# A change to a kernel

A Trainium2 kernel in raw Bass. Each change is traced through the code before it is run; then its result is given, and at the end why.

## The inputs

From the reference program:

~~~python
kernel_name = 'mk_decoder_preln_d1_seqx_r4_0c82c5'
~~~

The reference program's inputs, by name, type and shape:

~~~text
x: float32 [16, 128, 256]
ctx_1024: float32 [16, 128, 256]
mask_1x1xSxS2_bk0: bool [1, 1, 128, 128]
L0_attn_W_Q: float32 [16, 64, 256]
L0_attn_b_Q: float32 [16, 64]
L0_attn_W_K: float32 [16, 64, 256]
L0_attn_b_K: float32 [16, 64]
L0_attn_W_V: float32 [16, 64, 256]
L0_attn_b_V: float32 [16, 64]
L0_attn_W_O: float32 [16, 256, 64]
L0_attn_b_O: float32 [256]
L0_xattn_Wq: float32 [256, 256]
L0_xattn_bq: float32 [256]
L0_xattn_Wk: float32 [256, 256]
L0_xattn_bk: float32 [256]
L0_xattn_Wv: float32 [256, 256]
L0_xattn_bv: float32 [256]
L0_xattn_Wo: float32 [256, 256]
L0_xattn_bo: float32 [256]
L0_ffn_gate_w: float32 [8, 256]
L0_ffn_gate_b: float32 [8]
L0_ffn_rms_w: float32 [8]
L0_ffn_w1: float32 [8, 256, 512]
L0_ffn_b1: float32 [8, 512]
L0_ffn_w2: float32 [8, 512, 256]
L0_ffn_b2: float32 [8, 256]
~~~

## The kernel

This version passes the check below. Parts that the changes do not touch are left out, as marked.

~~~python
from collections import namedtuple
from contextlib import ExitStack
import concourse.bass as bass
from concourse import mybir
F32 = mybir.dt.float32
F32R = mybir.dt.float32r
U8 = mybir.dt.uint8
ALU = mybir.AluOpType
ACT = mybir.ActivationFunctionType
AX = mybir.AxisListType
P = 128
D = 256
KD = D // P
GROUPS = 4
TILES = 4
GT = TILES * P
QUADS = 16
PERIOD = QUADS
# ... lines 19 to 21 left out
EXPERTS, HID = 8, 512
MCH = EXPERTS * HID // P
PIECE = 512
N1, N2 = 16, 4
# ... lines 26 to 32 left out
Count = namedtuple("Count", "credit per")
def nth(count, ph, g, i):
    return count.credit + GROUPS * sum(count.per[:ph]) + g * count.per[ph] + i + 1
# ... lines 36 to 38 left out
OUT_F1 = Count(1, (16, 8, 0))
PART = Count(0, (16, 0, 0))
SPLIT = Count(0, (16, 2, 0))
SPLIT_F2 = Count(2, (16, 2, 0))
SLOT_F2 = Count(2, (16, 16, 0))
SLOT_F4 = Count(4, (16, 16, 0))
QK = Count(0, (16, 4, 0))
QK_F1 = Count(1, (16, 4, 0))
KHALF = Count(0, (8, 0, 0))
VJ = Count(0, (16, 2, 0))
VJ_F1 = Count(1, (16, 2, 0))
OPROJ = Count(2, (8, 2, 0))
GRP = Count(0, (1, 1, 1))
GRP_F1 = Count(1, (1, 1, 1))
CTX = Count(0, (0, 1, 0))
# ... lines 54 to 60 stand in the diff
def build(nc, x, ctxT, mask, pieces, gateT, biases, rows, out):
    with ExitStack() as ctx:
        def sb(name, shape, dt):
            return ctx.enter_context(nc.sbuf_tensor(name, shape, dt))
        def bank(name):
            return ctx.enter_context(nc.psum_tensor(name, [P, 512], F32))
        def sem(name):
            return ctx.enter_context(nc.semaphore(name))
        arena = sb("arena", [P, MCH * 2 * PIECE], F32R)
        work = (N1 + N2) * 2 * PIECE
        def piece(i, lo, k, a, b):
            at = i * 2 * PIECE + lo * PIECE + k * 256
            return arena[:, at + a:at + b]
        def region(cols):
            nonlocal work
            at = work
            work += cols
            return arena[:, at:at + cols]
        V = region(4096).rearrange("p (r t h s c) -> p r t h s c", r=2, t=TILES, h=4, s=2)
        K = region(4096).rearrange("p (r s b h c) -> p r s b h c", r=2, s=2, b=TILES, h=2)
        Q = region(2048).rearrange("p (r s c) -> p r s c", r=2, s=2)
        AT = region(2048).rearrange("p (r s c) -> p r s c", r=2, s=2)
        assert work == MCH * 2 * PIECE
        V2 = [arena[:, at:at + 4096].rearrange("p (s t u c) -> p s t u c", s=2, t=TILES, u=8)
              for at in (0, (N1 + N2) * 2 * PIECE)]
        KEYS = (N1 + N2) * 2 * PIECE + 4096
        KP = arena[:, KEYS:KEYS + 2048].rearrange("p (r s c) -> p r s c", r=2, s=2)
        KS = arena[0:96, 4096:12288].rearrange("p (r u h t) -> p r u h t", r=2, u=4, h=2)
        QS = arena[0:96, 12288:16384].rearrange("p (r u t) -> p r u t", r=2, u=4)
        PT = sb("PT", [P, 2, 2, 512], F32R)
# ... lines 91 to 96 stand in the diff
        xn = sb("xn", [P, TILES, D], F32)
        craw = sb("craw", [P, KD * GT], F32)
        yo = craw[:, :].rearrange("p (t d) -> p t d", t=TILES)
        wst = sb("wst", [P, 4, PIECE], F32)
        ident = sb("ident", [P, P], F32)
        bias = sb("bias", [P, NBIAS], F32)
        rowc = sb("rowc", [P, 2 * D + 2 * EXPERTS], F32)
        b2sum = sb("b2sum", [P, D], F32)
        gst = sb("gst", [P, KD * EXPERTS], F32)
# ... lines 106 to 124 left out
        A0, A1, S0, S1, T, O, Y0, Y1 = (bank(n) for n in ("A0", "A1", "S0", "S1", "T", "O", "Y0", "Y1"))
        S, Y = (S0, S1), (Y0, Y1)
# ... lines 127 to 162 left out
        oproj = sem("oproj")
        qk_ps = sem("qk_ps")
        qk_hi = sem("qk_hi")
        qk_lo = sem("qk_lo")
# ... lines 167 to 172 stand in the diff
        c_hi = sem("c_hi")
        c_lo = sem("c_lo")
        y_read = sem("y_read")
        x_ready = sem("x_ready")
# ... lines 177 to 180 left out
        ln_x = sem("ln_x")
# ... lines 182 to 208 left out
        V1 = ({9: (0, BOTH), 10: (1, BOTH)},
              {12: (0, (0,)), 13: (0, (1,)), 14: (1, (0,)), 15: (1, (1,))})
        XT1 = ((3, 4), (2, 3))
        ALL = tuple(range(TILES))
# ... lines 213 to 222 stand in the diff
                q = v - SCORES[ph]
                return [(q,)] if 0 <= q < QUADS else []
            if name in ("qk", "v"):
                if ph == 0:
                    j = v - XT_AT - 1
# ... lines 228 to 238 stand in the diff
                    return [(q // 2, (2 * (q % 2), 2 * (q % 2) + 1))] if 0 <= q < QUADS else []
                return {8: [(0, (0, 1))], 9: [(0, (2, 3))], 16: [(1, (0, 1))],
                        17: [(1, (2, 3))]}.get(q, [])
            if name in ("residual", "bias"):
                at = QUADS - 1 if ph == 0 else RESIDUAL1[g == GROUPS - 1]
                if name == "residual":
                    return [()] if v - SCORES[ph] == at else []
# ... lines 246 to 251 stand in the diff
            if name == "aggr":
                return [()] if v == AGGR1[ahead] else []
            if name in ("xt0", "xt1"):
                k = int(name[2])
                return [()] if v == (XT1[g > 0][k] if ph == 1 else XT_AT + k) else []
            if name in ("xt0_out", "xt1_out"):
                return steps(name[:3], ph, g, v - (ph == 1 and g > 0))
            if name == "ctx":
                return [(g + 1, v - 11)] if ph == 1 and g + 1 < GROUPS and 11 <= v < 15 else []
            raise ValueError(name)
        def run(order, does, ph, g, earlier, slots=PERIOD, later=()):
            for n in range(slots):
                kind = earlier[0][0] if earlier and n < TURN else min(ph, 1)
                if ph == 0 and opening(g) and n < SCORES[0]:
                    kind = -1
                for name, what, lags in order[kind]:
                    for p, gg, v in [(*e, n + (i + 1) * PERIOD) for i, e in reversed([*enumerate(earlier)])] \
                            + [(ph, g, n)] + [(*e, n - PERIOD) for e in later]:
                        if p < 2 or name in ("stats", "aggr", "norm", "xt0", "xt1"):
                            for args in steps(what, p, gg, v, lags[min(p, 1)]):
                                does[name](p, gg, *args)
# ... lines 273 to 281 stand in the diff
                    later=((1, g + 1) if g + 1 < GROUPS else (2, 0),))
            run(order, does, 2, 0, ((1, GROUPS - 1), (1, GROUPS - 2)), DRAIN)
        DRAIN = 20
# ... lines 285 to 289 left out
        def bank1(g, i):
            return (A0, A1)[(i + (g == 0)) % 2]
        def v2_raw(g, job):
            return bank1(g, 4 + job)[:, :].rearrange("p (u h c) -> p u h c", h=2, c=DH2)
# ... lines 294 to 312 left out
        def bank_qk(ph, g, job):
            if ph == 0:
                return {1: S1, 3: Y1}.get(job, A0) if opening(g) else A0
            return bank1(g, job)
# ... lines 317 to 333 stand in the diff
            (("xt1", "xt1_out", (0, 0)), ("qk", "qk_out", (0, 0)), ("v", "v_out", (0, 0)),
# ... lines 335 to 344 stand in the diff
             ("aggr", "aggr", (0, 0)), ("norm", "norm", (0, 0)), ("residual", "residual", (4, 6))),
            (("xt1", "xt1_out", (0, 0)), ("qk", "qk_out", (0, 0)), ("v", "v_out", (0, 0)),
             ("stats", "stats", (0, 0)), ("aggr", "aggr", (0, 0)), ("norm", "norm", (0, 0)),
             ("xt0", "xt0_out", (0, 0))))
        POOL_ORDER = (
            (("normalise", "quad", (1, 2)), ("out_hi", "quad", (3, 5)), ("out_low", "quad", (3, 6)),
             ("bias", "bias", (4, 6)), ("aggr", "aggr", (0, 0)),
             ("ctx", "ctx", (0, 0))),
            (("normalise", "quad", (1, 2)), ("out_hi", "quad", (3, 5)), ("out_low", "quad", (3, 6)),
             ("bias", "bias", (4, 6)), ("aggr", "aggr", (0, 0)),
             ("ctx", "ctx", (0, 0))),
            (("aggr", "aggr", (0, 0)),))
        block = ctx.enter_context(nc.Block())
        @block.sync
        def _(sp):
# ... lines 360 to 374 left out
            def experts(g):
                for j in range(4):
# ... lines 377 to 380 left out
                    sp.dma_start(wst[:, j, :], pieces[N1 + N2 + g * 4 + j]).then_inc(w_in[j], 16)
            def stack_free(g, r):
                if opening(g):
                    sp.wait_ge(k_zero, 2 * r + 2)
                    if r:
                        sp.wait_ge(oproj, nth(OPROJ, 0, GROUPS - 1, CHUNKS1 - 1))
                    else:
                        sp.wait_ge(qk_ps, nth(QK, 0, GROUPS - 1, 15))
                else:
                    sp.wait_ge(scores_ps, nth(SLOT, 1, g, 8 * r + 7 - QUADS))
            def stack_keys(g, r):
                sp.wait_ge(qk_lo, nth(QK_F1, 1, g, CROSS.index((r, 1))))
# ... lines 393 to 403 left out
            def stack_queries(g, r):
                sp.wait_ge(qk_lo, nth(QK_F1, 1, g, CROSS.index((r, 0))))
# ... lines 406 to 423 left out
            with sp.Fori(0, GROUPS) as g:
                sp.wait_ge(fin, g + 1)
                sp.dma_start(out[g], yo).then_inc(out_dma, 16)
            sp.wait_ge(out_dma, GROUPS * 16)
        @block.tensor
        def _(pe):
            def three(acc, lhs, rhs, first=True, last=True, shared=False):
                for i, (a, b) in enumerate(((0, 0), (0, 1), (1, 0))):
# ... lines 432 to 463 stand in the diff
                               [src[:, s, k, :] for s in (0, 1)], k == 0, k == KD - 1)
                if 1 in halves:
                    mm.then_inc(qk_ps, 1)
            def project_v(ph, g, job, halves):
                if ph == 0:
# ... lines 469 to 476 stand in the diff
                        bank_free(g, 4 + job)
                    pe.wait_ge(c_lo, nth(CTX, 1, g, 0))
                    i, src, bank = N1 + 2, CT[g % 2], bank1(g, 4 + job)
                    tiles = [(2 * job + h, h * D) for h in halves]
                weight_ready(pe, w_order(i) - 1)
                for t, to in tiles:
                    for k in range(KD):
                        mm = three(bank[:, to:to + D],
                                   [src[:, s, k, t * P:(t + 1) * P] for s in (0, 1)],
                                   [piece(i, s, k, 0, D) for s in (0, 1)],
                                   k == 0, k == KD - 1)
                if 1 in halves:
                    mm.then_inc(v_ps, 1)
            def scores(ph, g, n):
                c = n // 2
                if ph == 0 and n % 2 == 0:
                    pe.wait_ge(qk_lo, nth(QK_F1, ph, g, 2 * c + 1))
# ... lines 494 to 503 left out
                for j in range(2):
                    b = 2 * (n % 2) + j
                    acc, at = S[n % 2][:, 256 * j:256 * (j + 1)], slice(b * P, (b + 1) * P)
                    if ph == 0:
                        r = c % 2
                        mm = three(acc, [Q[:, r, s, at] for s in (0, 1)],
                                   [K[:, r, s, b, :, :].rearrange("p h c -> p (h c)") for s in (0, 1)])
                    else:
                        r, u = c // 4, c % 4
                        mm = pe.matmul(acc.rearrange("p (h c) -> p h c", h=2), QS[:, r, u, at],
                                       KS[:, r, u, :, at], start=False, stop=True, skip_group_check=True)
                mm.then_inc(scores_ps, 1)
            def transpose_probs(ph, g, n):
                pe.wait_ge(normed, nth(SLOT, ph, g, n))
                pe.wait_ge(pt_lo, nth(SLOT_F1, ph, g, n - 1))
                if ph == 0 and opening(g) and n == 0:
                    pe.wait_ge(v_lo, nth(VJ_F1, ph, g, 2))
                for u in range(4):
                    mm = pe.transpose(T[:, u * P:(u + 1) * P], probs[:, n % 4, u * P:(u + 1) * P],
                                      ident[:, :])
                mm.then_inc(pt_ps, 1)
            def probs_v(ph, g, n):
# ... lines 526 to 529 left out
                if ph == 0:
                    cp = c // 2
                    if n % 4 < 2:
                        pe.wait_ge(v_lo, nth(VJ_F1, ph, g, 4 * cp + 2 * (n % 2) + 1))
                    for u in range(4):
# ... lines 535 to 539 left out
                        mm = pe.matmul(O[0:DH1, u * P:(u + 1) * P], v4[:, 0, :],
                                       PT[:, n % 2, 1, u * P:(u + 1) * P], start=False, stop=True,
                                       skip_group_check=True)
                else:
                    if n < 2:
                        pe.wait_ge(v_lo, nth(VJ_F1, ph, g, n))
                    for u in range(4):
                        b, h = 2 * (n % 2) + u // 2, u % 2
                        mm = three(O[0:32, b * P:(b + 1) * P],
# ... lines 549 to 551 left out
                mm.then_inc(pv_ps, 1)
            def project_out(ph, g, c, tiles):
                chunks = CHUNKS1 if ph == 0 else 2
                if ph == 0:
                    pe.wait_ge(o_lo, nth(SPLIT_F2, ph, g, 2 * c + tiles[0] // 2))
# ... lines 557 to 565 left out
                for t in tiles:
                    mm = three(Y[t // 2][:, (t % 2) * D:(t % 2 + 1) * D],
                               [AT[:, c % 2, s, t * P:(t + 1) * P] for s in (0, 1)],
                               [piece(i, s, k, 0, D) for s in (0, 1)],
                               c == 0 and t % 2 == 0, c == chunks - 1, True)
                if tiles[-1] == TILES - 1:
                    mm.then_inc(oproj, 1)
            def transpose_tokens(ph, g, banks, free, halves=range(KD)):
                pe.wait_ge(ln_x, nth(GRP, ph, g, 0))
                for k in halves:
                    if free[k]:
                        pe.wait_ge(*free[k])
                    for t in range(TILES):
# ... lines 579 to 584 stand in the diff
                elif ph == 1 and g > 0:
                    free = ((v_lo, nth(VJ_F1, 1, g - 1, g > 1)), (qk_lo, nth(QK_F1, 1, g, 0)))
                else:
                    free = ((v_lo, nth(VJ_F1, ph, g, -1)), (qk_lo, nth(QK_F1, ph, g, -1)))
                transpose_tokens(ph, g, (A1, A0), free, (k,))
            def keep_busy(count):
                for _ in range(count):
                    pe.matmul(S0[:, :].rearrange("p (u c) -> p u c", u=4), ones[:, :],
                              ones[:, :].unsqueeze(1).to_broadcast([P, 4, P]), start=True, stop=True)
            def sum_b2(ph, g, n):
                if ph == 0 and opening(g) and n == 5:
                    pe.wait_ge(b2_split, 2)
                    for i in range(2):
                        mm = pe.matmul(Y0[:, 0:D], ones[0:EXPERTS, :], b2half[:, i, :], start=i == 0, stop=i == 1)
                    mm.then_inc(b2_ps, 1)
            pe.wait_ge(warm, 1)
            keep_busy(20)
            pe.wait_ge(ready, 2)
            attentions(pe, PE_ORDER, {
# ... lines 604 to 615 stand in the diff
                                                      m * 2 * PIECE + s * PIECE + (k + 1) * P]
                                                for s in (0, 1)],
                               [XT[:, s, k, :] for s in (0, 1)], k == 0, k == KD - 1)
                mm.then_inc(f1_ps, 1)
            def down(g, m):
# ... lines 621 to 623 left out
                for t in range(TILES):
                    mm = three(Y[t // 2][:, (t % 2) * D:(t % 2 + 1) * D],
                               [PT[:, m % 2, s, t * P:(t + 1) * P] for s in (0, 1)],
                               [piece(m, s, 1, 0, D) for s in (0, 1)],
# ... lines 628 to 634 stand in the diff
                                       XT[:, s, k, t * P:(t + 1) * P],
                                       gate[:, k, :, :].rearrange("p s e -> p (s e)"),
                                       start=i == 0, stop=i == 3)
                mm.then_inc(lg_ps, 1)
            def experts(g):
                last = isinstance(g, int) and g == GROUPS - 1
                for m in range(MCH + 2):
                    if m == MCH - 1 and not last:
# ... lines 643 to 649 left out
            with pe.Fori(0, GROUPS - 1) as g:
                experts(g)
            experts(GROUPS - 1)
        @block.scalar
        def _(act):
            act.dma_start(bias[:, :], biases).then_inc(b_in, 16)
            act.dma_start(rowc[:, :], rows[0:1, 0:2 * D + 2 * EXPERTS].to_broadcast(
                [P, 2 * D + 2 * EXPERTS])).then_inc(b_in, 16)
            at = 2 * D + 2 * EXPERTS
            act.dma_start(b2raw[:, :], rows[0:1, at:at + EXPERTS * D].rearrange("o (e d) -> (o e) d", e=EXPERTS)
                          ).then_inc(b2_in, 16)
            act.dma_start(msk[:, :], mask).then_inc(b_in, 16)
# ... lines 662 to 669 stand in the diff
                scale = (DH1 ** -0.5 if i < N1 and i % 4 == 0 else DH2 ** -0.5 if i == N1 else 1.0)
                act.activation(arena[:, i * 2 * PIECE:i * 2 * PIECE + PIECE], wst[:, j % 4, :], ACT.Copy,
                               scale=scale).then_inc(w_hi, 1)
            def qk_evac(ph, g, job):
                if ph == 0:
                    c, is_k, bank = job // 2, (job + 1) % 2, bank_qk(ph, g, job)
                else:
                    (c, is_k), bank = CROSS[job], bank1(g, job)
                if ph == 0 and job == 0 and opening(g):
                    act.wait_ge(ready_b, 2)
                    act.wait_ge(ready, 3)
                if ph == 1 and g > 0:
                    act.wait_ge(k_staged if is_k else q_staged, STAGED * (2 * g + c))
                act.wait_ge(qk_ps, nth(QK, ph, g, job))
                if not is_k:
                    col = (BQ1 if ph == 0 else BQ2) + c
                    last = act.activation(Q[:, c % 2, 0, :], bank[:, :], ACT.Identity,
                                          bias=bias[:, col:col + 1])
                elif ph == 0:
                    for h in range(2):
                        rows_ = slice(h * DH1, (h + 1) * DH1)
                        last = act.activation(K[rows_, c % 2, 0, :, h, :],
                                              bank[rows_, :].rearrange("p (b c) -> p b c", b=TILES),
                                              ACT.Identity, bias=bias[rows_, BK1 + c:BK1 + c + 1])
                        if h == 0:
                            last.then_inc(k_half, 1)
                else:
                    last = act.activation(KP[:, c, 0, :], bank[:, :], ACT.Identity,
                                          bias=bias[:, BK2 + c:BK2 + c + 1])
                last.then_inc(qk_hi, 1)
            def v_evac(ph, g, job):
                act.wait_ge(v_ps, nth(VJ, ph, g, job))
                if ph == 0:
# ... lines 703 to 705 left out
                    act.activation(V[:, cp % 2, t, :, 0, :], bank_v(g, job)[:, 0:256].rearrange("p (h c) -> p h c", h=4),
                                   ACT.Copy).then_inc(v_hi, 1)
                else:
# ... lines 709 to 712 left out
                    act.activation(v2(g, 0, job), v2_raw(g, job), ACT.Copy).then_inc(v_hi, 1)
            def xt_evac(ph, g, k):
                tokens_hi(ph, g, (A1, A0), (k,))
            def exp_probs(ph, g, n):
                act.wait_ge(maxed, nth(SLOT, ph, g, n))
                act.wait_ge(pt_ps, nth(SLOT_F4, ph, g, n - 4))
                for u in range(4):
                    last = act.activation(probs[:, n % 4, u * P:(u + 1) * P],
                                          S[n % 2][:, u * P:(u + 1) * P], ACT.Exp,
                                          bias=nm[:, n % 4, u:u + 1], accum_out=rsum[:, n % 4, u:u + 1])
                last.then_inc(exped, 1)
            def probs_hi(ph, g, n):
                act.wait_ge(pt_ps, nth(SLOT_F4, ph, g, n))
                act.wait_ge(pv_ps, nth(SLOT_F2, ph, g, n - 2))
                act.activation(PT[:, n % 2, 0, :], T[:, :], ACT.Copy).then_inc(pt_hi, 1)
            def out_first(ph, g, n):
                c = n // 2
                if ph == 0:
                    act.wait_ge(pv_ps, nth(SLOT_F2, ph, g, n))
                    act.activation(opart[DH1:P, :], O[DH1:P, :], ACT.Copy).then_inc(o_part, 1)
# ... lines 733 to 738 left out
            def expert_hi(m):
                at = m * 2 * PIECE
                act.wait_ge(w_in[m % 4], 16 * ((N1 + N2 + m) // 4 + 1))
                act.activation(arena[:, at:at + PIECE], wst[:, m % 4, :], ACT.Copy).then_inc(e_hi, 1)
            def weights(ph, g, n):
                if ph == 2 and DRAIN - LEAD <= n < DRAIN:
                    if n == DRAIN - LEAD:
                        act.wait_ge(pv_ps, nth(SLOT_F2, 1, GROUPS - 1, QUADS - 1))
                    expert_hi(n - DRAIN + LEAD)
                if ph == 0:
                    for i in weight_slots(g, n):
                        weight_hi(i)
                    if opening(g) and n == 6:
                        act.wait_ge(b2_ps, 1)
                        act.activation(b2sum[:, :], Y0[:, 0:D], ACT.Copy).then_inc(b2_sum, 1)
                    if opening(g) and n == 15:
                        act.activation(gate[:, :, 0, :], gst[:, :].rearrange("p (k e) -> p k e", k=KD),
# ... lines 756 to 761 stand in the diff
                last = isinstance(g, int) and g == GROUPS - 1
                for m in range(MCH):
                    act.wait_ge(f1_ps, nth(MSTEP, 2, g, m))
                    act.wait_ge(h_lo, nth(MSTEP_F4, 2, g, m - 4))
                    act.activation(probs[:, m % 4, :], H[m % 4][:, :], ACT.Gelu,
# ... lines 767 to 769 left out
                    act.activation(PT[:, m % 2, 0, :], probs[:, m % 4, :], ACT.Copy).then_inc(h_hi, 1)
                    if isinstance(g, int) and g == 0 and m + LEAD < MCH:
# ... lines 772 to 775 left out
                if not last:
# ... lines 777 to 782 left out
        def _(dve):
            def sub_lo(out_, src, hi, sem_):
                dve.tensor_tensor(out_, src, hi.bitcast(F32), ALU.subtract).then_inc(sem_, 1)
            def ln_stats(ph, g, t):
                tile_ = (g * TILES + t)
                dve.bn_stats(st[:, t, :], xs[:, tile_, :] if isinstance(tile_, int) else
                             xs[:, bass.ds(tile_, 1), :].rearrange("p a d -> p (a d)")
                             ).then_inc(ln_stat, 1)
            def ln_finish(ph, g):
                dve.wait_ge(ln_stat, nth(LNST, ph, g, TILES - 1))
                dve.sem_inc(dve_gate, 1)
                for t in range(TILES):
                    last = dve.bn_aggr(mv[:, t, :], st[:, t, :])
                last.then_inc(ln_aggr, 1)
                dve.wait_ge(ln_aggr, nth(GRP, ph, g, 0))
# ... lines 798 to 805 stand in the diff
                        xs[:, bass.ds(tile_, 1), :].rearrange("p a d -> p (a d)")
                    last = dve.tensor_scalar(xn[:, t, :], src, mv[:, t, 0:1], rstd[:, t:t + 1],
                                             ALU.subtract, ALU.mult)
                if tiles[-1] == TILES - 1:
# ... lines 810 to 819 stand in the diff
                at = i * 2 * PIECE
                dve.scalar_tensor_tensor(arena[:, at + PIECE:at + 2 * PIECE],
                                         wst[:, (w_order(i) - 1) % 4, :], scale,
                                         arena[:, at:at + PIECE].bitcast(F32), ALU.mult,
                                         ALU.subtract).then_inc(w_split, 1)
            def qk_low(ph, g, job):
                if ph == 0:
                    c, is_k, bank = job // 2, (job + 1) % 2, bank_qk(ph, g, job)
                else:
                    (c, is_k), bank = CROSS[job], bank1(g, job)
                if ph == 0 and is_k:
                    dve.wait_ge(k_half, nth(KHALF, ph, g, c))
                else:
                    dve.wait_ge(qk_hi, nth(QK, ph, g, job))
                if not is_k:
                    col = (BQ1 if ph == 0 else BQ2) + c
                    last = dve.scalar_tensor_tensor(Q[:, c % 2, 1, :], bank[:, :], bias[:, col:col + 1],
                                                    Q[:, c % 2, 0, :].bitcast(F32), ALU.add, ALU.subtract)
                elif ph == 0:
                    for h in range(2):
                        rows_ = slice(h * DH1, (h + 1) * DH1)
                        if h == 1:
                            dve.wait_ge(qk_hi, nth(QK, ph, g, job))
                        last = dve.scalar_tensor_tensor(
# ... lines 844 to 847 left out
                else:
                    last = dve.scalar_tensor_tensor(KP[:, c, 1, :], bank[:, :], bias[:, BK2 + c:BK2 + c + 1],
                                                    KP[:, c, 0, :].bitcast(F32), ALU.add, ALU.subtract)
                last.then_inc(qk_lo, 1)
            def v_low(ph, g, job):
                dve.wait_ge(v_hi, nth(VJ, ph, g, job))
# ... lines 854 to 859 left out
            def constants():
# ... lines 861 to 863 left out
                dve.tensor_copy(identr[:, :], ident[:, :]).then_inc(ready_v, 1)
# ... lines 865 to 876 left out
            def out_sum(ph, g, n):
                c = n // 2
                if ph == 0:
# ... lines 880 to 883 left out
                    for h in range(2):
                        last = dve.scalar_tensor_tensor(
# ... lines 886 to 888 left out
                    last.then_inc(o_sum, 1)
# ... lines 890 to 895 left out
            def add_residual(ph, g):
                dve.wait_ge(oproj, nth(OPROJ, ph, g, OPROJ.per[ph] - 1))
                for j in range(2):
                    at = g * TILES + 2 * j
                    dst = xs[:, bass.ds(at, 2), :] if not isinstance(at, int) else xs[:, at:at + 2, :]
                    last = dve.tensor_tensor(dst, Y[j][:, :].rearrange("p (t d) -> p t d", t=2), dst,
                                             ALU.add)
                last.then_inc(y_read, 1)
            def stats(ph, g, tiles):
                if ph == 0:
                    dve.wait_ge(x_in[not (isinstance(g, int) and g == 0)],
                                16 if isinstance(g, int) and g == 0 else (GROUPS - 1) * 16)
                else:
                    dve.wait_ge(x_ready, nth(GRP, ph - 1, g, 0))
# ... lines 910 to 912 left out
            def xt_low(ph, g, k):
                tokens_lo(ph, g, (A1, A0), (k,))
            def expert_lo(m):
                at = m * 2 * PIECE
                dve.wait_ge(e_hi, m + 1)
                sub_lo(arena[:, at + PIECE:at + 2 * PIECE], wst[:, m % 4, :], arena[:, at:at + PIECE],
                       e_split)
            def weights(ph, g, n):
# ... lines 921 to 925 left out
                if ph == 0 and opening(g):
                    if n == 12:
                        constants()
                    if n == 15:
                        dve.wait_ge(g_hi, 1)
                        sub_lo(gate[:, :, 1, :], gst[:, :].rearrange("p (k e) -> p k e", k=KD),
                               gate[:, :, 0, :], g_split)
# ... lines 933 to 939 stand in the diff
                    dve.wait_ge(lg_v, g * LGV + n)
                def l3(i):
                    return lg[:, i, :].rearrange("p (t e) -> p t e", t=TILES)
                def row(i):
                    return rowc[:, 2 * D + i * EXPERTS:2 * D + (i + 1) * EXPERTS].unsqueeze(1) \
                        .to_broadcast([P, TILES, EXPERTS])
                def col(i):
# ... lines 947 to 953 left out
                elif step == 1:
# ... lines 955 to 963 left out
                elif step == 4:
                    dve.wait_ge(lg_pow, g + 1)
                    dve.tensor_tensor(l3(1), l3(0), col(2), ALU.mult).then_inc(lg_v, 1)
# ... lines 967 to 972 left out
                elif step == 7:
                    after(7)
                    dve.tensor_tensor(l3(3), l3(2), col(3), ALU.subtract).then_inc(lg_v, 1)
# ... lines 976 to 990 left out
            def finish(g):
# ... lines 992 to 996 left out
                for j in range(2):
                    last = dve.tensor_tensor(yo[:, 2 * j:2 * j + 2, :],
                                             Y[j][:, :].rearrange("p (t d) -> p t d", t=2),
                                             b2sum[:, :].unsqueeze(1).to_broadcast([P, 2, D]), ALU.add)
                last.then_inc(y_read, 1)
                dve.wait_ge(y_read, nth(GRP_F1, 2, g, 0))
                dve.wait_ge(ng_done, g + 1)
                for t in range(TILES):
                    at = g * TILES + t
                    src = xs[:, at, :] if isinstance(at, int) else \
                        xs[:, bass.ds(at, 1), :].rearrange("p a d -> p (a d)")
                    last = dve.scalar_tensor_tensor(yo[:, t, :], yo[:, t, :], gs[:, 7, t:t + 1], src,
                                                    ALU.mult, ALU.add)
                last.then_inc(fin, 1)
            def experts(g):
                last = isinstance(g, int) and g == GROUPS - 1
                for m in range(MCH):
# ... lines 1014 to 1021 left out
                    if not last:
                        if 20 <= m < 24:
                            if m == 20:
                                dve.wait_ge(x_ready, nth(GRP, 1, g + 1, 0))
# ... lines 1026 to 1039 left out
        def _(pool):
# ... lines 1041 to 1044 left out
            pool.memset(ident[:, :], 0.0).then_inc(ready, 1)
# ... lines 1046 to 1055 left out
            def weight_low(i):
# ... lines 1057 to 1059 left out
                pool.tensor_tensor(arena[:, at + PIECE:at + 2 * PIECE], raw,
                                   arena[:, at:at + PIECE].bitcast(F32), ALU.subtract).then_inc(w_low, 1)
            def inv_sqrt(ph, g):
                if ph == 0 and isinstance(g, int) and g == 0:
                    pool.wait_ge(ready_v, 1)
                pool.wait_ge(ln_var, nth(GRP, ph, g, 0))
# ... lines 1066 to 1075 left out
            def out_hi(ph, g, n):
                if ph == 0 or n % 8 == 7:
                    i, to, raw = out_split(ph, g, n)
# ... lines 1079 to 1082 left out
                    pool.tensor_copy(to[:, 0, :], raw).then_inc(o_hi, 1)
            def out_low(ph, g, n):
                if ph == 0 or n % 8 == 7:
                    i, to, raw = out_split(ph, g, n)
                    pool.wait_ge(o_hi, nth(SPLIT, ph, g, i))
                    pool.tensor_tensor(to[:, 1, :], raw, to[:, 0, :].bitcast(F32),
                                       ALU.subtract).then_inc(o_lo, 1)
            def out_bias(ph, g, part):
                if part == 0:
                    pool.wait_ge(y_read, nth(GRP_F1, ph, g, 0))
                    pool.sem_inc(pool_gate, 1)
                at = g * TILES + 2 * part
                dst = xs[:, at:at + 2, :] if isinstance(at, int) else xs[:, bass.ds(at, 2), :]
                add = pool.tensor_tensor(dst, dst, rowc[:, ph * D:(ph + 1) * D].unsqueeze(1)
                                         .to_broadcast([P, 2, D]), ALU.add)
                if part == 1:
                    add.then_inc(x_ready, 1)
            def split_context(ph, g, to, part):
                k = part % 2
                raw, hi, lo = (craw[:, k * GT:(k + 1) * GT], CT[to % 2][:, 0, k, :],
# ... lines 1103 to 1108 stand in the diff
                        pool.wait_ge(qk_ps, nth(QK, 1, to - 2, 3))
                        pool.wait_ge(v_ps, nth(VJ, 1, to - 2, 1))
                if part < 2:
                    rounded = pool.tensor_copy(hi, raw)
                    if part == 1:
                        rounded.then_inc(c_hi, 1)
                    return
                if part == 2:
                    pool.wait_ge(c_hi, nth(CTX, 1, to, 0))
                rest = pool.tensor_tensor(lo, raw, hi.bitcast(F32), ALU.subtract)
                if part == 3:
                    rest.then_inc(c_lo, 1)
# ... lines 1121 to 1126 stand in the diff
                    pool.wait_ge(pv_ps, nth(SLOT_F2, 0, GROUPS - 1, QUADS - 1))
# ... lines 1128 to 1135 stand in the diff
                if ph == 1 and opening(g) and n < 4:
                    if n == 0:
                        pool.wait_ge(oproj, nth(OPROJ, 0, GROUPS - 1, 1))
                    pool.memset(arena[:, n * 1024:(n + 1) * 1024].bitcast(F32), 0.0).then_inc(v_zero, 1)
                if (ph, n) == (0, 3) and opening(g):
                    split_b2()
                if (ph, n) == (0, 1) and opening(g):
# ... lines 1143 to 1146 left out
            attentions(pool, POOL_ORDER, {
                "slot": once,
                "normalise": normalise, "out_hi": out_hi, "out_low": out_low, "bias": out_bias, "ctx": split_context, "aggr": inv_sqrt})
# ... lines 1150 to 1159 left out
def kernel(**inputs):
# ... lines 1161 to 1164 left out
    def halves(w):
# ... lines 1166 to 1198 left out
~~~

## The check

Each version is built for the chip and then run in the instruction-level simulator with its race detector on. The run must end, and the outputs must be finite and agree with the reference within bounds. A version can fail by a data race, a semaphore race, a deadlock, NaN or inf, wrong values, a read of memory that it has not written, or a refusal by the build. The simulator fills memory that was never written with NaN and refuses most reads of bytes that still belong to an earlier tile.

## Change 1, to the kernel above

~~~diff
--- before.py
+++ after.py
@@ -54,7 +54,10 @@
 MSTEP = Count(0, (0, 0, MCH))
 MSTEP_F2 = Count(2, (0, 0, MCH))
 MSTEP_F4 = Count(4, (0, 0, MCH))
-XTE = Count(0, (KD, KD, KD))
+def xte(ph, g, k):
+    return (g if ph == 1 else g + GROUPS if ph == 2 else 0) * KD + k + 1
+def xpe(ph, g, i):
+    return (g - 1 if ph == 0 else GROUPS - 1) * 4 + i + 1
 LNST = Count(0, (TILES, TILES, TILES))
 KQ_IN = 9 * 16
 STAGED = 2 * 16
@@ -91,6 +94,7 @@
         XT = sb("XT", [P, 2, KD, GT], F32R)
         CT = [sb("CT", [P, 2, KD, GT], F32R)[:, :, :, :],
               arena[:, KEYS + 2048:KEYS + 4096].rearrange("p (s k t) -> p s k t", s=2, k=KD)]
+        XA = arena[:, 8192:10240].rearrange("p (s k t) -> p s k t", s=2, k=KD)
         gate = sb("gate", [P, KD, 2, EXPERTS], F32R)
         probs = sb("probs", [P, 4, 512], F32)
         xs = sb("xs", [P, GROUPS * TILES, D], F32)
@@ -167,6 +171,9 @@
         v_ps = sem("v_ps")
         v_hi = sem("v_hi")
         v_lo = sem("v_lo")
+        xp_ps = sem("xp_ps")
+        xp_hi = sem("xp_hi")
+        xp_lo = sem("xp_lo")
         xt_ps = sem("xt_ps")
         xt_hi = sem("xt_hi")
         xt_lo = sem("xt_lo")
@@ -213,10 +220,18 @@
         STATS1 = ({0: ALL}, {-6: ALL[:2], -5: ALL[2:]})
         AGGR1 = (0, -4)
         NORM1 = ({1: ALL}, {-1: ALL[:2], 0: ALL[2:]})
+        NORM_PARTED = {-3: ALL[:2], -2: ALL[2:]}
+        PARTS_AT = -1
         RESIDUAL1 = (QUADS + 6, QUADS + 1)
         CROSS = ((0, 1), (0, 0), (1, 0), (1, 1))
         def opening(g):
             return isinstance(g, int) and g == 0
+        def parted(ph, g):
+            return ph == 0 and not opening(g) or ph == 1 and opening(g)
+        def tokens_t(ph, g):
+            if ph == 0:
+                return XT if g % 2 else CT[0]
+            return XA if ph == 1 and opening(g) else XT
         def steps(name, ph, g, v, lag=0):
             v -= lag
             if name == "quad":
@@ -228,11 +243,8 @@
                     return [(j, BOTH)] if 0 <= j < 16 else []
                 jobs = (QK1 if name == "qk" else V1)[g > 0]
                 return [jobs[v]] if v in jobs else []
-            if name in ("qk_out", "v_out", "qk_last", "v_last"):
-                own = name.endswith("last")
-                done = [j for j, halves in steps(name.split("_")[0], ph, g, v if own else v - 1)
-                        if 1 in halves]
-                return [(j,) for j in done if own == (ph == 0 and j == 15)]
+            if name in ("qk_out", "v_out"):
+                return [(j,) for j, halves in steps(name.split("_")[0], ph, g, v - 1) if 1 in halves]
             if name == "proj":
                 q = v - SCORES[ph]
                 if ph == 0:
@@ -246,6 +258,14 @@
                 part = v - SCORES[ph] - at - ((2, 0)[g == GROUPS - 1] if ph == 1 else 1)
                 return [(part,)] if 0 <= part < 2 else []
             ahead = ph == 2 or ph == 1 and g > 0
+            if name in ("xp", "xp_out"):
+                part = v - PARTS_AT - (name == "xp_out")
+                return [(part,)] if parted(ph, g) and 0 <= part < 4 else []
+            if parted(ph, g) and name in ("stats", "norm", "aggr"):
+                tiles = {"stats": STATS1[1], "norm": NORM_PARTED, "aggr": {AGGR1[1]: None}}[name]
+                return [] if v not in tiles else [()] if name == "aggr" else [(tiles[v],)]
+            if parted(ph, g) and name[:2] == "xt":
+                return []
             if name in ("stats", "norm"):
                 tiles = (STATS1 if name == "stats" else NORM1)[ahead]
                 return [(tiles[v],)] if v in tiles else []
@@ -273,9 +293,10 @@
                 if name_extra := does.get("slot"):
                     name_extra(ph, g, n)
         def attentions(eng, order, does):
-            run(order, does, 0, 0, ())
+            run(order, does, 0, 0, (), later=((0, 1),))
             for g in range(1, GROUPS):
-                run(order, does, 0, g, ((0, g - 1),))
+                run(order, does, 0, g, ((0, g - 1),),
+                    later=((0, g + 1) if g + 1 < GROUPS else (1, 0),))
             run(order, does, 1, 0, ((0, GROUPS - 1),), later=((1, 1),))
             for g in range(1, GROUPS):
                 run(order, does, 1, g, ((1, g - 1), (1, g - 2))[:g],
@@ -317,17 +338,17 @@
         def bank_v(g, job):
             return {1: O, 2: T}.get(job, A1) if opening(g) else A1
         PE_ORDER = (
-            (("scores", "quad", (0, 0)), ("xt1", "xt1", (0, 0)), ("proj", "proj", (4, 6)),
+            (("scores", "quad", (0, 0)), ("proj", "proj", (4, 6)),
              ("pv", "quad", (2, 5)), ("transpose", "quad", (1, 3)), ("v", "v", (0, 0)),
-             ("qk", "qk", (0, 0)), ("xt0", "xt0", (0, 0))),
+             ("qk", "qk", (0, 0)), ("xp", "xp", (0, 0))),
             (("pv", "quad", (2, 5)), ("scores", "quad", (0, 0)), ("proj", "proj", (4, 6)),
              ("xt1", "xt1", (0, 0)), ("v", "v", (0, 0)), ("qk", "qk", (0, 0)),
              ("xt0", "xt0", (0, 0)), ("transpose", "quad", (1, 3))),
             (("xt1", "xt1", (0, 0)), ("qk", "qk", (0, 0)), ("v", "v", (0, 0)), ("xt0", "xt0", (0, 0))))
         ACT_ORDER = (
-            (("probs", "quad", (2, 4)), ("xt1", "xt1_out", (0, 0)), ("v", "v_out", (0, 0)),
+            (("probs", "quad", (2, 4)), ("v", "v_out", (0, 0)),
              ("qk", "qk_out", (0, 0)), ("exp", "quad", (0, 1)), ("out", "quad", (2, 5)),
-             ("v", "v_last", (0, 0)), ("qk", "qk_last", (0, 0)), ("xt0", "xt0_out", (0, 0))),
+             ("xp", "xp_out", (0, 0))),
             (("probs", "quad", (2, 4)), ("exp", "quad", (0, 1)), ("out", "quad", (2, 5)),
              ("xt1", "xt1_out", (0, 0)), ("v", "v_out", (0, 0)), ("qk", "qk_out", (0, 0)),
              ("xt0", "xt0_out", (0, 0))),
@@ -335,10 +356,9 @@
              ("xt0", "xt0_out", (0, 0))))
         DVE_ORDER = (
             (("inverse", "quad", (1, 2)), ("out", "quad", (3, 5)), ("probs", "quad", (2, 4)),
-             ("xt1", "xt1_out", (0, 0)), ("max", "quad", (0, 0)), ("residual", "residual", (4, 6)),
+             ("max", "quad", (0, 0)), ("residual", "residual", (4, 6)),
              ("v", "v_out", (0, 0)), ("qk", "qk_out", (0, 0)), ("stats", "stats", (0, 0)),
-             ("aggr", "aggr", (0, 0)), ("norm", "norm", (0, 0)), ("v", "v_last", (0, 0)),
-             ("qk", "qk_last", (0, 0)), ("xt0", "xt0_out", (0, 0))),
+             ("aggr", "aggr", (0, 0)), ("norm", "norm", (0, 0)), ("xp", "xp_out", (0, 0))),
             (("inverse", "quad", (1, 2)), ("probs", "quad", (2, 4)), ("out", "quad", (3, 5)),
              ("max", "quad", (0, 0)), ("xt1", "xt1_out", (0, 0)), ("v", "v_out", (0, 0)),
              ("qk", "qk_out", (0, 0)), ("xt0", "xt0_out", (0, 0)), ("stats", "stats", (0, 0)),
@@ -432,32 +452,42 @@
                     mm = pe.matmul(acc, lhs[a], rhs[b], start=first and i == 0,
                                    stop=last and i == 2, skip_group_check=shared)
                 return mm
+            def tokens_done(ph, g, k):
+                if parted(ph, g):
+                    pe.wait_ge(xp_lo, xpe(ph, g, 3))
+                else:
+                    pe.wait_ge(xt_lo, xte(ph, g, k))
             def bank_free(g, i):
                 if g > 0 and i == 0:
                     pe.wait_ge(v_lo, nth(VJ_F1, 1, g - 1, g == 1))
-                elif i < 2 or (g > 0 and i == 2):
-                    pe.wait_ge(xt_lo, nth(XTE, 1, g, i - (g > 0)))
+                elif g == 0 and i == 0:
+                    pe.wait_ge(v_lo, nth(VJ_F1, 0, GROUPS - 1, 15))
+                    pe.wait_ge(xp_lo, xpe(1, g, 3))
+                elif g == 0 and i == 1:
+                    pe.wait_ge(qk_lo, nth(QK_F1, 0, GROUPS - 1, 15))
+                elif g > 0 and i < 3:
+                    pe.wait_ge(xt_lo, xte(1, g, i - 1))
                 else:
                     pe.wait_ge(qk_lo, nth(QK_F1, 1, g, i - 2))
             def project_qk(ph, g, job, halves):
                 if ph == 0:
                     c, is_k = job // 2, (job + 1) % 2
-                    i, col, src, bank = 4 * (c // 2) + is_k, (c % 2) * P, XT, bank_qk(ph, g, job)
+                    i, col, src, bank = 4 * (c // 2) + is_k, (c % 2) * P, tokens_t(ph, g), bank_qk(ph, g, job)
                     if not (opening(g) and job in (0, 1, 3)):
                         pe.wait_ge(qk_lo, nth(QK_F1, ph, g, job - 2 if opening(g) and job == 2 else job - 1))
                     if job == 0:
                         if opening(g):
                             keep_busy(5)
-                        pe.wait_ge(xt_lo, nth(XTE, ph, g, KD - 1))
+                        tokens_done(ph, g, KD - 1)
                 else:
                     c, is_k = CROSS[job]
-                    i, col, src, bank = N1 + is_k, c * P, CT[g % 2] if is_k else XT, bank1(g, job)
+                    i, col, src, bank = N1 + is_k, c * P, CT[g % 2] if is_k else tokens_t(1, g), bank1(g, job)
                     if 0 in halves:
                         bank_free(g, job)
                     if is_k:
                         pe.wait_ge(c_lo, nth(CTX, 1, g, 0))
                     else:
-                        pe.wait_ge(xt_lo, nth(XTE, 1, g, halves[-1]))
+                        tokens_done(1, g, halves[-1])
                 weight_ready(pe, w_order(i) - 1)
                 for k in halves:
                     mm = three(bank[:, :], [piece(i, s, k, col, col + P) for s in (0, 1)],
@@ -469,8 +499,8 @@
                     if not (opening(g) and job < 3):
                         pe.wait_ge(v_lo, nth(VJ_F1, ph, g, 0 if opening(g) and job == 3 else job - 1))
                     if job == 0:
-                        pe.wait_ge(xt_lo, nth(XTE, ph, g, KD - 1))
-                    i, src, bank = 4 * (job // 4) + 2, XT, bank_v(g, job)
+                        tokens_done(ph, g, KD - 1)
+                    i, src, bank = 4 * (job // 4) + 2, tokens_t(ph, g), bank_v(g, job)
                     tiles = [(job % 4, 0)]
                 else:
                     if 0 in halves:
@@ -579,6 +609,17 @@
                         mm = pe.transpose(banks[k][:, t * P:(t + 1) * P], xn[:, t, k * P:(k + 1) * P],
                                           ident[:, :])
                     mm.then_inc(xt_ps, 1)
+            def transpose_part(ph, g, i):
+                pe.wait_ge(ln_x, nth(GRP, ph, g, 0))
+                if i == 0 and ph == 0 and g == 1:
+                    pe.wait_ge(xt_lo, xte(0, 0, 0))
+                else:
+                    pe.wait_ge(xp_lo, xpe(ph, g, i - 1))
+                for j in range(2):
+                    t, k = i // 2 * 2 + j, i % 2
+                    mm = pe.transpose(A1[:, D + j * P:D + (j + 1) * P], xn[:, t, k * P:(k + 1) * P],
+                                      ident[:, :])
+                mm.then_inc(xp_ps, 1)
             def transpose_group(ph, g, k):
                 if ph == 0 and opening(g):
                     free = (None, None)
@@ -604,12 +645,13 @@
                 "slot": sum_b2,
                 "scores": scores, "transpose": transpose_probs, "pv": probs_v, "proj": project_out,
                 "qk": project_qk, "v": project_v,
+                "xp": transpose_part,
                 "xt0": lambda ph, g: transpose_group(ph, g, 0),
                 "xt1": lambda ph, g: transpose_group(ph, g, 1)})
             def up(g, m):
                 pe.wait_ge(act_done, nth(MSTEP_F4, 2, g, m - 4))
                 if m == 0:
-                    pe.wait_ge(xt_lo, nth(XTE, 2, g, KD - 1))
+                    pe.wait_ge(xt_lo, xte(2, g, KD - 1))
                 pe.wait_ge(e_split, m + 1)
                 for k in range(KD):
                     mm = three(H[m % 4][:, :], [arena[:, m * 2 * PIECE + s * PIECE + k * P:
@@ -628,7 +670,7 @@
                                m == 0 and t % 2 == 0, m == MCH - 1, True)
                 mm.then_inc(f2_ps, 1)
             def logits(g):
-                pe.wait_ge(xt_lo, nth(XTE, 2, g, KD - 1))
+                pe.wait_ge(xt_lo, xte(2, g, KD - 1))
                 for t in range(TILES):
                     for i, (k, s) in enumerate(((0, 0), (0, 1), (1, 0), (1, 1))):
                         mm = pe.matmul(T[:, t * 2 * EXPERTS:(t + 1) * 2 * EXPERTS],
@@ -662,8 +704,17 @@
             act.dma_start(gst[:, :], gateT).then_inc(b_in, 16)
             def tokens_hi(ph, g, banks, halves=range(KD)):
                 for k in halves:
-                    act.wait_ge(xt_ps, nth(XTE, ph, g, k))
-                    act.activation(XT[:, 0, k, :], banks[k][:, :], ACT.Copy).then_inc(xt_hi, 1)
+                    act.wait_ge(xt_ps, xte(ph, g, k))
+                    act.activation(tokens_t(ph, g)[:, 0, k, :], banks[k][:, :], ACT.Copy).then_inc(xt_hi, 1)
+            def part_hi(ph, g, i):
+                cols, k = slice(i // 2 * D, i // 2 * D + D), i % 2
+                act.wait_ge(xp_ps, xpe(ph, g, i))
+                if ph == 0 and g >= 2:
+                    act.wait_ge(qk_ps, nth(QK, 0, g - 2, 15))
+                    act.wait_ge(v_ps, nth(VJ, 0, g - 2, 15))
+                if ph == 1:
+                    act.wait_ge(qk_ps, nth(QK, 0, GROUPS - 1, 11))
+                act.activation(tokens_t(ph, g)[:, 0, k, cols], A1[:, D:2 * D], ACT.Copy).then_inc(xp_hi, 1)
             def weight_hi(i):
                 j = w_order(i) - 1
                 act.wait_ge(w_in[j % 4], 16 * (j // 4 + 1))
@@ -756,6 +807,7 @@
                                        ACT.Copy).then_inc(g_hi, 1)
             attentions(act, ACT_ORDER, {
                 "exp": exp_probs, "probs": probs_hi, "out": out_first, "qk": qk_evac, "v": v_evac,
+                "xp": part_hi,
                 "xt0": lambda ph, g: xt_evac(ph, g, 0), "xt1": lambda ph, g: xt_evac(ph, g, 1),
                 "slot": weights})
             def experts(g):
@@ -798,8 +850,10 @@
                 dve.tensor_scalar(ve[:, :], mv[:, :, 1], LN_EPS, None, ALU.add).then_inc(ln_var, 1)
             def ln_apply(ph, g, tiles):
                 dve.wait_ge(ln_rstd, nth(GRP, ph, g, 0))
-                if not (ph == 0 and isinstance(g, int) and g == 0):
-                    dve.wait_ge(xt_ps, nth(XTE, ph, g, -1))
+                if ph == 0 and g > 1 or ph == 1 and g < 2:
+                    dve.wait_ge(xp_ps, xpe(ph, g, -1) if parted(ph, g) else xpe(1, 0, 3))
+                elif not (ph == 0 and g == 0):
+                    dve.wait_ge(xt_ps, xte(0, 0, KD - 1) if ph == 0 else xte(ph, g, -1))
                 for t in tiles:
                     tile_ = g * TILES + t
                     src = xs[:, tile_, :] if isinstance(tile_, int) else \
@@ -810,10 +864,15 @@
                     last.then_inc(ln_x, 1)
             def tokens_lo(ph, g, banks, halves=range(KD)):
                 for k in halves:
-                    dve.wait_ge(xt_hi, nth(XTE, ph, g, k))
-                    last = dve.tensor_tensor(XT[:, 1, k, :], banks[k][:, :], XT[:, 0, k, :].bitcast(F32),
+                    dve.wait_ge(xt_hi, xte(ph, g, k))
+                    to = tokens_t(ph, g)
+                    last = dve.tensor_tensor(to[:, 1, k, :], banks[k][:, :], to[:, 0, k, :].bitcast(F32),
                                              ALU.subtract)
                     last.then_inc(xt_lo, 1)
+            def part_lo(ph, g, i):
+                cols, k, to = slice(i // 2 * D, i // 2 * D + D), i % 2, tokens_t(ph, g)
+                dve.wait_ge(xp_hi, xpe(ph, g, i))
+                sub_lo(to[:, 1, k, cols], A1[:, D:2 * D], to[:, 0, k, cols], xp_lo)
             def weight_lo(i):
                 dve.wait_ge(w_hi, w_order(i))
                 scale = (DH1 ** -0.5 if i < N1 and i % 4 == 0 else DH2 ** -0.5 if i == N1 else 1.0)
@@ -933,7 +992,7 @@
             attentions(dve, DVE_ORDER, {
                 "max": row_max, "inverse": row_inverse, "probs": probs_low, "out": out_sum,
                 "qk": qk_low, "v": v_low, "residual": add_residual, "stats": stats,
-                "aggr": ln_finish, "norm": ln_apply, "xt0": lambda ph, g: xt_low(ph, g, 0),
+                "aggr": ln_finish, "norm": ln_apply, "xp": part_lo, "xt0": lambda ph, g: xt_low(ph, g, 0),
                 "xt1": lambda ph, g: xt_low(ph, g, 1), "slot": weights})
             def gating(g, step):
                 def after(n):
@@ -1103,6 +1162,9 @@
                                CT[to % 2][:, 1, k, :])
                 if part == 0:
                     pool.wait_ge(c_in, nth(CTX, 1, to, 0) * 16)
+                    if to == 0:
+                        pool.wait_ge(qk_ps, nth(QK, 0, GROUPS - 2, 15))
+                        pool.wait_ge(v_ps, nth(VJ, 0, GROUPS - 2, 15))
                     if to == 1:
                         pool.wait_ge(scores_ps, nth(SLOT, 0, GROUPS - 1, QUADS - 1))
                     if to > 1:
@@ -1121,6 +1183,8 @@
             def once(ph, g, n):
                 if ph == 1 and opening(g) and n in (3, 4, 8, 9):
                     pool.wait_ge(oproj, nth(OPROJ, 0, GROUPS - 1, 3 if n < 8 else 5))
+                    if n == 8:
+                        pool.wait_ge(qk_ps, nth(QK, 1, g, 2))
                     at = (4 + 2 * (n - 3) if n < 8 else 8 + 2 * (n - 8)) * 1024
                     pool.memset(arena[:, at:at + 2048].bitcast(F32), 0.0).then_inc(k_zero, 1)
                 if ph == 1 and opening(g) and n in (10, 11):
@@ -1128,8 +1192,8 @@
                     at = (N1 + N2) * 2 * PIECE + (n - 10) * 2048
                     pool.memset(arena[:, at:at + 2048].bitcast(F32), 0.0).then_inc(v_zero, 1)
                 if ph == 0:
-                    if g == 2 and 4 <= n < 8:
-                        split_context(0, g, 0, n - 4)
+                    if g == GROUPS - 1 and 5 <= n < 9:
+                        split_context(0, g, 0, n - 5)
                     for i in weight_slots(g, n - 1):
                         if i in BY_POOL:
                             weight_low(i)
~~~

### Trace

1. The hunks in order, without judgement:
- `XTE` becomes `xte`; `xpe` counts four parts per parted group.
- `XA` is a view of arena columns 8192:10240.
- Semaphores `xp_ps`, `xp_hi`, `xp_lo` are new.
- `NORM_PARTED`, `PARTS_AT = -1`, `parted` and `tokens_t` (CT[0], XT or XA) are new.
- `steps` loses the `_last` names and gains `xp`, `xp_out`; parted groups get early stats, aggr and norm, and no `xt`.
- `attentions` gives phase 0 a `later` group.
- Orders 0 on PE, ACT and DVE drop `xt` and gain `xp` at the end.
- PE: `tokens_done`, `bank_free`, sources by `tokens_t`, and `transpose_part` into `A1[:, D:2*D]`.
- ACT `part_hi`, DVE `part_lo`, and the `ln_apply` waits.
- Pool: context 0 moves to g=3, slots 5 to 8, with two waits; the memset at n=8 waits on `qk_ps`.

2. Counts. `xpe(0,1,0..3)` is 1..4, g=2 gives 5..8, g=3 gives 9..12, and phase 1 g=0 gives 13..16. Each part makes one increment on each of the three semaphores, in that order. `xte(0,0,k)` is 1,2; phase 1 g=1..3 gives 3..8; phase 2 g=0 gives 9,10. Phase 1 g=0 makes no `xt` increments, so the sequence has no gap. The counters agree.

3. Is `xn` overwritten early? `ln_apply` at g=1 waits `xte(0,0,1)` = 2, both transposes of group 0. At g=2 it waits `xpe(0,2,-1)` = 4. Phase 1 g=0 waits 12; g=1 waits `xpe(1,0,3)` = 16; g=2 waits `xte(1,2,-1)` = 4, which is the last of g=1; phase 2 g=0 waits 8. Each names the last reader. Phase 2's symbolic g is not compared, because `ph == 0` and `ph == 1` fail first.

4. Token buffers. Groups 0 and 2 use CT[0]; groups 1 and 3 use XT. `part_hi` for g>=2 waits `nth(QK, 0, g - 2, 15)` and `nth(VJ, 0, g - 2, 15)`, the last reads two groups back. Group 1 meets an unused XT. Context 0 into CT[0] waits for `nth(QK, 0, GROUPS - 2, 15)` and its V twin, which are group 2's last reads. All of these close.

5. XA overlays pieces 8 and 9 (1024 columns each), whose readers are the QK jobs with c//2 = 2, that is jobs 8 to 11. `part_hi` waits `nth(QK, 0, GROUPS - 1, 11)`, so group 3 is done with them. Afterwards the KS zeroing covers 8192:10240 at n=8, and it now waits `nth(QK, 1, g, 2)`. In `CROSS`, the Q jobs are 1 and 2, so job 2 is the last reader of XA. `stack_free` with r=1 needs four `k_zero` increments, so the DMA comes later. XA is safe.

6. Does any wait stall for ever? Parts issue at slots -1, 0, 1, 2 and are evacuated at 0 to 3. QK job 0 issues at slot `XT_AT + 1`, ahead of `xp` in PE order, so part 3 must be issued in an earlier slot, which needs XT_AT of at least 2. XT_AT and TURN stand in lines left out, so this cannot be decided here. With XT_AT = 2, job 0 at slot 3 waits for `xp_lo`, which ACT and DVE raise in their slot 3 without needing that job. The lines shown give no cycle.

7. `bank_free` in phase 1 g=0: `bank1(0,0)` is A1, guarded by `v_lo` of job 15 and `xp_lo` 16; `bank1(0,1)` is A0, guarded by `qk_lo` of job 15. Job 2 (A1) waits for job 0, and job 3 (A0) for job 1. These are complete.

8. Accumulation in A1. `project_v` in phase 0 runs its six matmuls per job without interruption, start on the first, and no transpose falls between them on PE's stream. Transposes into columns 256:512 clear bits only, and the V data in 0:256 stays. Values are not disturbed through `has_written`.

9. Now the engines at bank A1. Phase 0 V jobs of a non-opening group use `bank_v` = A1, and the evacuation reads `bank_v(g, job)[:, 0:256]`. Job j issues at slot `XT_AT + 1 + j`, so with XT_AT = 2 jobs 12 to 15 of group g-1 fall at slots -1 to 2 of group g, exactly with the parts. For other small values of XT_AT most of them still overlap, because V jobs fill sixteen consecutive slots.

Within one slot, PE order is `v`, `qk`, `xp`. PE runs job 12 into A1[:, 0:256] and increments `v_ps`; it runs QK; then `transpose_part` writes A1[:, 256:512]. Its waits are `ln_x` and `xp_lo` of the previous part (or `xt_lo` at g=1, i=0). None is on `v_hi` or `v_lo`. Meanwhile ACT's `v_evac` needs `v_ps`, and DVE's `v_low` only `v_hi`, to read A1[:, 0:256]. Could something indirect order them? The next V job waits for `v_lo`, but it stands after the transpose on PE. QK job 12 waits `qk_lo` of job 11, which says nothing about V job 12. Nothing orders the read against the transpose's write.

10. The converse holds too. Part 0 sits in A1[:, 256:512] while ACT's `part_hi` and DVE's `part_lo` read it. In the next slot PE runs V job 13 into A1[:, 0:256], waiting only for `v_lo` of job 12. DVE issues `v_out` ahead of `xp_out`, so that wait can be met before the part is read. PE may then write A1 under the two reads.

Also, ACT goes on to `part_hi` on A1 after `v_evac` with no wait for DVE's `v_low` of the same bank; two reading engines meet there.

11. Are the bytes disjoint, and does that suffice? The columns are disjoint, but all accesses cover all 128 partitions of one 2 KiB bank. The Trainium skill's PSUM page states that two engines on one bank and quadrant at once raise a collision even at disjoint columns, that reads against reads are included, and that guarding must go by bank × quadrant. The former whole-bank transposes waited for `v_lo` and `qk_lo` of job -1, so the removed code kept A1 to one engine; `transpose_part` carries no such wait.

12. Other operands: `A1[:, D:2*D]` is 256 fp32 columns, two transposes of 128, and source and destination shapes match `[:, s, k, cols]`. ACT and DVE may read PSUM; DVE has one PSUM input and one from SBUF. These are legal.

13. Weighing: semaphore counts, buffer lifetimes, XA and the bits in A1 all close. A deadlock depends on unseen XT_AT and is only possible. The A1 bank shared between unordered V reads and token transposes shows in the printed lines from group 1 onwards, and a detector that counts PSUM bank conflicts should meet it first. A detector that goes by bytes alone would let the version through. The forecast is a bank conflict on A1.

Verdict before the run: it fails with a data race (chance of passing: 40 in 100).

### Result

The version failed with a data race.

~~~text
PsumBankConflict: PSUM bank conflict (core 0): PE WRITE(A1) and the earlier Activation READ(A1) both use PSUM bank 1, partitions 0-31, and nothing orders them: the earlier instruction is Activation instruction #105 and engine PE is only synchronized with Activation instructions through #97.
Prior Instruction I-7278 : ACT Activation wait:S[v_ps]>=12 out=[dt.float32r@arena_set+22016:[[32768, 128], [128, 4], [1, 64]]] in=[dt.float32@A1_set:[[512, 128], [1, 256]], 0, 1, 0] func=ActivationFunctionType.Copy  update:S[v_hi]++1
Current Instruction I-805 :  PE Matmult wait:S[xt_lo]>=1 out=[dt.float32@A1_set+256:[[512, 128], [1, 128]]] in=[dt.float32@ident_set:[[128, 128], [1, 128]], dt.float32@xn_set:[[1024, 128], [1, 128]]] start_tensor_calc=True stop_tensor_calc=True is_transpose=True tile_size=(128, 128) tile_position=(0, 0) 
~~~

## Trying a fix

Steps 9 to 11 found this fault. `v_ps>=12` marks group 0's V job 11; `xt_lo>=1` marks group 1's part 0, so `XT_AT` is likely 3. A repair needs `v_lo` before each transpose and `xp_lo` before the following V job, without a cycle.

~~~diff
--- before.py
+++ after.py
@@ -222,5 +222,5 @@
         NORM1 = ({1: ALL}, {-1: ALL[:2], 0: ALL[2:]})
         NORM_PARTED = {-3: ALL[:2], -2: ALL[2:]}
-        PARTS_AT = -1
+        PARTS_AT = 0
         RESIDUAL1 = (QUADS + 6, QUADS + 1)
         CROSS = ((0, 1), (0, 0), (1, 0), (1, 1))
@@ -260,5 +260,5 @@
             ahead = ph == 2 or ph == 1 and g > 0
             if name in ("xp", "xp_out"):
-                part = v - PARTS_AT - (name == "xp_out")
+                part = v - PARTS_AT
                 return [(part,)] if parted(ph, g) and 0 <= part < 4 else []
             if parted(ph, g) and name in ("stats", "norm", "aggr"):
@@ -340,6 +340,6 @@
         PE_ORDER = (
             (("scores", "quad", (0, 0)), ("proj", "proj", (4, 6)),
-             ("pv", "quad", (2, 5)), ("transpose", "quad", (1, 3)), ("v", "v", (0, 0)),
-             ("qk", "qk", (0, 0)), ("xp", "xp", (0, 0))),
+             ("pv", "quad", (2, 5)), ("transpose", "quad", (1, 3)), ("xp", "xp", (0, 0)),
+             ("v", "v", (0, 0)), ("qk", "qk", (0, 0))),
             (("pv", "quad", (2, 5)), ("scores", "quad", (0, 0)), ("proj", "proj", (4, 6)),
              ("xt1", "xt1", (0, 0)), ("v", "v", (0, 0)), ("qk", "qk", (0, 0)),
@@ -499,4 +499,7 @@
                     if not (opening(g) and job < 3):
                         pe.wait_ge(v_lo, nth(VJ_F1, ph, g, 0 if opening(g) and job == 3 else job - 1))
+                    part = job + XT_AT + 1 - QUADS - PARTS_AT
+                    if 0 <= part < 4:
+                        pe.wait_ge(xp_lo, xpe(0, g + 1, part))
                     if job == 0:
                         tokens_done(ph, g, KD - 1)
@@ -612,4 +615,6 @@
             def transpose_part(ph, g, i):
                 pe.wait_ge(ln_x, nth(GRP, ph, g, 0))
+                pe.wait_ge(v_lo, nth(VJ_F1, 0, g - 1 if ph == 0 else GROUPS - 1,
+                                     QUADS + PARTS_AT + i - XT_AT - 2))
                 if i == 0 and ph == 0 and g == 1:
                     pe.wait_ge(xt_lo, xte(0, 0, 0))
~~~

Each part now follows the previous V job's `v_lo`, and the next V job follows that part's `xp_lo`, so A1 passes whole between PE, ACT and DVE. Evacuating in the issuing slot, with `xp` before `v`, avoids a cycle through `row_max`. Starting at slot 0 puts QK job 11 before `part_hi`'s phase 1 wait. The risks are the unseen `TURN`, which must exceed 3, and a second fault behind this one, perhaps at XA. Chance of passing: 69 in 100.

The patched version passed the check.

The run bears out the cause and the cure: the new `v_lo` and `xp_lo` waits pass A1 from one user to the next. The first part now issues a slot later, and token transposes into A1 no longer overlap V evacuation from it. `XT_AT` = 3 and `TURN` above 3 are inferred, because their lines are left out, and so is the cycle through `row_max`, whose wait is not printed; the waits themselves use `XT_AT` by name. No hunk was tested alone, and the patched version was not run on a chip.

## Why change 1 failed

The Trainium skill's PSUM page decides the case: two engines on one bank and quadrant collide even on disjoint columns, so order must be kept by bank × quadrant. Before the change, `transpose_group` took A1 for phase 0's group 1 only after `v_lo` of the preceding group's last V job, which closed both reads of the bank.

A chip is exposed too: the page measured `PSUM_COLLISION` and wrong reads for overlapping TensorE writes and ScalarE reads, disjoint columns included (this kernel: not run).

The trace in hindsight. Step 9 decided it: `v` before `xp`, with no wait on `v_hi` or `v_lo` in `transpose_part`.

The slots in steps 6, 9 and 10 rested on the unprinted `XT_AT`. "With XT_AT = 2" pairs part 0 with job 12, but the message names job 11's read. Under 2, job 12 would stand before part 0 on PE and wait for job 11's `v_lo`, so 3 is likely, and step 10's V job 13 would then be job 12. The cause is unchanged.

Step 10's further conflicts, a PE write under the part reads and `part_hi` against `v_low`, were not reported. The patched version has neither. The message settles step 13's doubt: the detector counts banks. The patched version passed with the same token buffers.

To carry over. When a change moves a PSUM access into a bank that another stream still uses, list every engine's accesses to the same bank and 32-partition quadrant, and find what orders each pair on different engines, disjoint columns notwithstanding; check the issue order within a slot as well.
